# A change to a kernel

A Trainium2 kernel in Tile for eight cores. Each change is traced through the code before it is run; then its result is given, and at the end why.

## The inputs

From the reference program:

~~~python
kernel_name = 'mk_hybrid_d1_jaxref_r8_621e21'
~~~

The reference program's inputs, by name, type and shape, before any split over the cores:

~~~text
L0_attn_a_q: bfloat16 [4, 1024, 128]
L0_attn_a_w_qs: bfloat16 [128, 1024]
L0_attn_a_w_ks: bfloat16 [128, 1024]
L0_attn_a_w_vs: bfloat16 [128, 1024]
L0_attn_a_w_rel_pos_k: bfloat16 [192, 1024]
L0_attn_a_rel_embed_bias: bfloat16 [1, 8, 1, 128]
L0_attn_a_rel_pos_bias: bfloat16 [1, 8, 1, 128]
L0_attn_a_w_out: bfloat16 [1024, 128]
L0_attn_a_b_out: bfloat16 [128]
L0_attn_b_Wq: bfloat16 [128, 128]
L0_attn_b_bq: bfloat16 [128]
L0_attn_b_Wk: bfloat16 [128, 8]
L0_attn_b_bk: bfloat16 [8]
L0_attn_b_Wv: bfloat16 [128, 8]
L0_attn_b_bv: bfloat16 [8]
L0_attn_b_Wo: bfloat16 [128, 128]
L0_attn_b_bo: bfloat16 [128]
L0_ffn_Wg: bfloat16 [8, 128]
L0_ffn_W1: bfloat16 [8, 512, 128]
L0_ffn_b1: bfloat16 [8, 512]
L0_ffn_Wo: bfloat16 [128, 256]
L0_ffn_bo: bfloat16 [128]
~~~

## The kernel

This version passes the check below.

~~~python
import math
import numpy as np
import ml_dtypes
import concourse.bass as bass
from concourse import mybir
BF = mybir.dt.bfloat16
F32 = mybir.dt.float32
U32 = mybir.dt.uint32
I32 = mybir.dt.int32
ALU = mybir.AluOpType
ACTF = mybir.ActivationFunctionType
AX = mybir.AxisListType
CORES = ("core_a", "core_b", "hbm")
UNITS = ((0, 1), (2,), (3,))
UW = 1151
def input_shard_spec():
    return {"L0_attn_a_q": (("core_a", "core_b"), None, None)}
def _features():
    length, n = 1024, 32
    a = np.arange(0, length).astype(np.float64)[:, None]
    half = 2.0 ** np.linspace(3.0, 10.0, n)
    fe = np.exp(-math.log(2.0) / half[None] * a)
    cw = 2.0 ** np.arange(1, n + 1) - 1.0
    fc = (cw[None] > a).astype(np.float64)
    sd = length / (2.0 * n)
    mean = np.linspace(length / n, float(length), n)[None]
    conc = (mean / sd) ** 2
    rate = mean / sd**2
    with np.errstate(divide="ignore"):
        lu = np.where(a > 0, (conc - 1) * np.log(np.maximum(a, 1e-300)), -np.inf) - rate * a
    lnorm = np.vectorize(math.lgamma)(conc) - conc * np.log(rate)
    p = np.exp(lu - lnorm) + 1e-8
    return fe, fc, p / p.max(1, keepdims=True)
def _tables():
    fe, fc, fg = _features()
    v = np.zeros((64, 1024))
    c = np.zeros((96, 64))
    _, _, vt = np.linalg.svd(fe[1:].T, full_matrices=False)
    b = vt[:21]
    s = np.abs(b).max(1, keepdims=True)
    v[0:21, 1:] = b / s
    c[0:32, 0:21] = (fe[1:].T @ b.T) * s[:, 0]
    v[21:30, 1:] = fc[1:, 1:10].T
    c[33:42, 21:30] = np.eye(9)
    v[30, 1:] = 1.0
    c[42:64, 30] = 1.0
    v[31:63, 1:] = fg[1:].T
    c[64:96, 31:63] = np.eye(32)
    v[63, 0] = 1.0
    f0 = np.concatenate([fe[0], fc[0], fg[0]])
    t = np.zeros((128, 2048))
    for col in range(2047):
        d = col - 1023
        if d >= 0:
            t[0:64, col] = v[:, d]
        if d < 0:
            t[64:128, col] = v[:, -d]
    r1 = np.zeros((96, 128))
    r2 = np.zeros((96, 128))
    r1[:, 0:64] = c
    r1[:, 64:128] = c
    r2[:, 0:64] = c
    r2[:, 64:128] = -c
    r1[:, 63] = f0
    r1[:, 127] = f0
    return t, r1, r2
def _bf(a):
    return np.ascontiguousarray(a).astype(ml_dtypes.bfloat16)
class _K:
    pass
def kernel(tc, ins, outs):
    nc = tc.nc
    q_in = ins["L0_attn_a_q"]
    table, r1, r2 = _tables()
    cst = np.zeros((128, 128 + 128 + 128 + 128 + 16 + 8))
    cst[:, 0:128] = np.eye(128)
    cst[0:96, 128:256] = r1
    cst[0:96, 256:384] = r2
    for g in range(4):
        for d in range(8):
            cst[d, 384 + 32 * g + d] = 1.0
    for d in range(8):
        cst[8 + d, 512 + d] = 1.0
    cst[:, 528:536] = np.arange(8)[None]
    tri = (np.arange(128)[:, None] <= np.arange(128)[None]).astype(np.float64)
    masks = np.zeros((2, 128, 2, 128))
    masks[0, :, 0] = tri
    masks[1, :, 0] = 1.0
    masks[1, :, 1] = tri
    cst_d = nc.inline_tensor(_bf(cst), name="cst")
    tab_d = nc.inline_tensor(_bf(table), name="postab")
    msk_d = nc.inline_tensor(_bf(masks), name="masks")
    pid = nc.partition_id()
    par = pid % 2
    bat = pid // 2
    with (
        tc.sbuf_pool(name="wt", bufs=1) as wt,
        tc.sbuf_pool(name="wk", bufs=2) as wk,
        tc.tile_pool(name="dr", bufs=4, space=bass.MemoryType.DRAM) as dr,
    ):
        bal = {"a": 0.0, "d": 0.0}
        phase = {"ps": None, "slots": {}, "turn": {}, "mark": ""}
        def psum_phase(name, slots):
            if phase["ps"] is not None:
                phase["cm"].__exit__(None, None, None)
            phase["cm"] = tc.psum_pool(name=name, bufs=1, reuse_waits="tile")
            phase.update(ps=phase["cm"].__enter__(), slots=slots, turn={})
        def pt_(shape, dt, name, tag):
            banks = phase["slots"][tag]
            if isinstance(banks, int):
                return phase["ps"].tile(shape, dt, name=name, tag=tag, bufs=banks)
            k = phase["turn"].get(tag, 0)
            phase["turn"][tag] = k + 1
            b, bufs = banks[k % len(banks)]
            return phase["ps"].tile(shape, dt, name=name, tag=f"bank{b}_{bufs}_{tag == 'hp'}", bufs=bufs, offset=2048 * b)
        psum_phase("ps0", {"s": 8})
        def pick(n):
            ca, cd = n * 0.833 + 60, n * 1.042 + 70
            if bal["a"] + ca <= bal["d"] + cd:
                bal["a"] += ca
                return "a"
            bal["d"] += cd
            return "d"
        def evac(out, in_, scale=None, bias=None, eng=None):
            n = 1
            for s in in_.shape[1:]:
                n *= s
            e = eng or pick(n)
            if e == "a":
                if bias is None and scale is None:
                    nc.scalar.copy(out, in_)
                else:
                    nc.scalar.activation(
                        out, in_, ACTF.Identity, bias=0.0 if bias is None else bias,
                        scale=1.0 if scale is None else scale,
                    )
            else:
                if bias is None and scale is None:
                    nc.vector.tensor_copy(out, in_)
                elif bias is None:
                    nc.vector.tensor_scalar(out, in_, scale, None, ALU.mult)
                elif scale is None:
                    nc.vector.tensor_scalar(out, in_, bias, None, ALU.add)
                else:
                    nc.vector.tensor_scalar(out, in_, scale, bias, ALU.mult, ALU.add)
        x_k = wt.tile([128, 8, 128], BF, name="x_k")
        nc.sync.dma_start(out=x_k[:], in_=q_in[0].rearrange("(j p) d -> p j d", p=128))
        cst_s = wt.tile([128, 536], BF, name="cst_s")
        nc.scalar.dma_start(out=cst_s[:], in_=cst_d[:, :])
        eye = cst_s[:, 0:128]
        wq = wt.tile([128, 1024], BF, name="wq")
        nc.scalar.dma_start(out=wq[:], in_=ins["L0_attn_a_w_qs"][:, :])
        wkk = wt.tile([128, 1024], BF, name="wkk")
        nc.scalar.dma_start(out=wkk[:], in_=ins["L0_attn_a_w_ks"][:, :])
        wr1 = wt.tile([96, 1024], BF, name="wr1")
        nc.sync.dma_start(out=wr1[:], in_=ins["L0_attn_a_w_rel_pos_k"][0:96, :])
        wr2 = wt.tile([96, 1024], BF, name="wr2")
        nc.sync.dma_start(out=wr2[:], in_=ins["L0_attn_a_w_rel_pos_k"][96:192, :])
        rb = wt.tile([16, 128], BF, name="rb")
        nc.scalar.dma_start(out=rb[0:8, :], in_=ins["L0_attn_a_rel_embed_bias"][0, :, 0, :])
        nc.scalar.dma_start(out=rb[8:16, :], in_=ins["L0_attn_a_rel_pos_bias"][0, :, 0, :])
        tab = wt.tile([128, 1919], BF, name="tab")
        nc.sync.dma_start(out=tab[:], in_=tab_d[:, bass.ds(128 - 128 * par, 1919)])
        wv = wt.tile([128, 1024], BF, name="wv")
        nc.sync.dma_start(out=wv[:], in_=ins["L0_attn_a_w_vs"][:, :])
        wout = wt.tile([128, 8, 128], BF, name="wout")
        nc.sync.dma_start(out=wout[:], in_=ins["L0_attn_a_w_out"][:].rearrange("(h v) d -> v h d", v=128))
        w1 = wt.tile([128, 32, 128], BF, name="w1")
        nc.sync.dma_start(out=w1[:], in_=ins["L0_ffn_W1"][:].rearrange("e (p c) d -> (e p) c d", c=32))
        xn1 = wt.tile([128, 8, 129], BF, name="xn1")
        nc.gpsimd.memset(xn1[:, :, 128:129], 1.0)
        ones8 = wt.tile([8, 128], BF, name="ones8")
        nc.gpsimd.memset(ones8[:], 1.0)
        bqp = wt.tile([128, 4], BF, name="bqp")
        nc.gpsimd.memset(bqp[:], 0.0)
        wqp = wt.tile([128, 4, 4, 32], BF, name="wqp")
        nc.gpsimd.memset(wqp[:], 0.0)
        b1 = wt.tile([128, 32], BF, name="b1")
        nc.gpsimd.dma_start(out=b1[:], in_=ins["L0_ffn_b1"][:].rearrange("e (p c) -> (e p) c", c=32))
        wg = wt.tile([8, 128], BF, name="wg")
        nc.gpsimd.dma_start(out=wg[:], in_=ins["L0_ffn_Wg"][:, :])
        wo = wt.tile([128, 256], BF, name="wo")
        nc.gpsimd.dma_start(out=wo[:], in_=ins["L0_ffn_Wo"][:, :])
        bout = wt.tile([128, 128], BF, name="bout")
        nc.gpsimd.dma_start(out=bout[:], in_=ins["L0_attn_a_b_out"][:].unsqueeze(0).to_broadcast([128, 128]))
        bo = wt.tile([128, 128], BF, name="bo")
        nc.gpsimd.dma_start(out=bo[:], in_=ins["L0_ffn_bo"][:].unsqueeze(0).to_broadcast([128, 128]))
        bwq = wt.tile([128, 128], BF, name="bwq")
        nc.gpsimd.dma_start(out=bwq[:], in_=ins["L0_attn_b_Wq"][:, :])
        bwkv = wt.tile([128, 16], BF, name="bwkv")
        bwo = wt.tile([128, 128], BF, name="bwo")
        nc.gpsimd.dma_start(out=bwo[:], in_=ins["L0_attn_b_Wo"][:, :])
        bbo = wt.tile([128, 128], BF, name="bbo")
        nc.gpsimd.dma_start(out=bbo[:], in_=ins["L0_attn_b_bo"][:].unsqueeze(0).to_broadcast([128, 128]))
        bkv = wt.tile([16, 1], BF, name="bkv")
        with nc.allow_non_contiguous_dma(reason="small operands"):
            nc.gpsimd.dma_start(out=bwkv[:, 0:8], in_=ins["L0_attn_b_Wk"][:, :])
            nc.gpsimd.dma_start(out=bwkv[:, 8:16], in_=ins["L0_attn_b_Wv"][:, :])
            bqv = ins["L0_attn_b_bq"][:].rearrange("(t g d) -> g d t", g=4, d=8)
            for g in range(4):
                nc.gpsimd.dma_start(out=bqp[32 * g : 32 * g + 8, :], in_=bqv[g])
            nc.gpsimd.dma_start(out=bkv[0:8, :], in_=ins["L0_attn_b_bk"][:].unsqueeze(1))
            nc.gpsimd.dma_start(out=bkv[8:16, :], in_=ins["L0_attn_b_bv"][:].unsqueeze(1))
        msk = wt.tile([128, 2, 128], BF, name="msk")
        nc.sync.dma_start(out=msk[:], in_=msk_d[bass.ds(par, 1)].squeeze(0))
        iota8 = wt.tile([128, 8], F32, name="iota8")
        nc.gpsimd.tensor_copy(iota8[:], cst_s[:, 528:536])
        nc.gpsimd.tensor_copy(wqp[:, :, :, 0:8], bwq[:].rearrange("p (t g d) -> p t g d", t=4, g=4))
        bq_s = wt.tile([128, 4], F32, name="bq_s")
        isq8 = 1.0 / math.sqrt(8.0)
        nc.gpsimd.tensor_scalar(bq_s[:], bqp[:], isq8, None, ALU.mult)
        bkv_s = wt.tile([16, 1], F32, name="bkv_s")
        nc.gpsimd.tensor_copy(bkv_s[:], bkv[:])
        def after(later, earlier):
            tc.add_manual_dep(
                later.ins, earlier.ins.name,
                mybir.DependencyInfo(mybir.DependencyClass.NoSync, mybir.DependencyReason.DATA),
                reason="accumulation order in a bank",
            )
        def wk_(shape, dt, name, **kw):
            return wk.tile(shape, dt, name=name + phase["mark"], **kw)
        def rsqrt_dve(rs, v, n):
            ih = wk_([128, 8], I32, name="rq_i")
            a = wk_([128, 8], F32, name="rq_a")
            nc.vector.tensor_scalar(ih[:, 0:n], v.bitcast(I32), 1, None, ALU.logical_shift_right)
            nc.vector.tensor_scalar(rs.bitcast(I32), ih[:, 0:n], -1, 0x5F1FFFF9, ALU.mult, ALU.add)
            for c3, c1 in ((-0.703952253, 1.68191391), (-0.5, 1.5)):
                nc.vector.tensor_tensor(a[:, 0:n], rs, rs, ALU.mult)
                nc.vector.scalar_tensor_tensor(a[:, 0:n], a[:, 0:n], c3, v, ALU.mult, ALU.mult)
                nc.vector.scalar_tensor_tensor(rs, a[:, 0:n], c1, rs, ALU.add, ALU.mult)
        def layernorm(xt, n, out, name):
            st = wk_([128, 8, 6], F32, name="ln_st")
            mv = wk_([128, 8, 2], F32, name="ln_mv")
            rs = wk_([128, 8], F32, name="ln_rs")
            ve = wk_([128, 8], F32, name="ln_ve")
            for i in range(n):
                nc.vector.bn_stats(st[:, i, :], xt[:, i, :])
            for i in range(n):
                nc.vector.bn_aggr(mv[:, i, :], st[:, i, :])
            nc.vector.tensor_scalar(ve[:, 0:n], mv[:, 0:n, 1], 1e-5, None, ALU.add)
            rsqrt_dve(rs[:, 0:n], ve[:, 0:n], n)
            for i in range(n):
                nc.vector.tensor_scalar(
                    out[:, i, :], xt[:, i, :], mv[:, i, 0:1], rs[:, i : i + 1], ALU.subtract, ALU.mult
                )
        def transpose_to(out, xn, n, bias=None, tag="small", eng="d"):
            for j0 in range(0, n, 4):
                m = min(4, n - j0)
                tp = pt_([128, 512], BF, "tp", tag)
                for j in range(m):
                    nc.tensor.transpose(tp[:, j * 128 : (j + 1) * 128], xn[:, j0 + j, :], eye)
                evac(out[:, j0 * 128 : (j0 + m) * 128], tp[:, 0 : m * 128], bias=bias, eng=eng)
        def wtrans(src, name, tag, eng=None):
            dst = wt.tile([128, 8, 128], BF, name=name)
            tp = pt_([128, 1024], BF, "wtp", tag)
            for h in range(8):
                nc.tensor.transpose(tp[:, h * 128 : (h + 1) * 128], src[:, h * 128 : (h + 1) * 128], eye)
            evac(dst[:].rearrange("p h d -> p (h d)"), tp[:], eng=eng)
            return dst
        wqT = wtrans(wq, "wqT", "s", "a")
        wkT = wtrans(wkk, "wkT", "s", "a")
        tp = pt_([128, 16], BF, "rbp", "s")
        nc.tensor.transpose(tp[:], rb[:], eye[0:16, 0:16])
        rbT = wt.tile([128, 16], BF, name="rbT")
        evac(rbT[:], tp[:], eng="a")
        wpmT = wt.tile([128, 8, 128], BF, name="wpmT")
        for h0 in (0, 4):
            tp = pt_([128, 512], F32, "wpp", "s")
            for h in range(4):
                hs = slice((h0 + h) * 128, (h0 + h + 1) * 128)
                o = tp[:, h * 128 : (h + 1) * 128]
                nc.tensor.matmul(o, wr1[:, hs], cst_s[0:96, 128:256], start=True, stop=False)
                nc.tensor.matmul(o, wr2[:, hs], cst_s[0:96, 256:384], start=False, stop=True)
            evac(wpmT[:, h0 : h0 + 4, :].rearrange("p h d -> p (h d)"), tp[:], eng="a")
        scale = 128.0**-0.5
        amat = wt.tile([128, 8, 128], BF, name="amat")
        bmat = wt.tile([128, 8, 128], BF, name="bmat")
        for dst, rhs in ((amat, wkT), (bmat, wpmT)):
            for h0 in (0, 4):
                tp = pt_([128, 512], F32, "abp", "s")
                for h in range(4):
                    nc.tensor.matmul(
                        tp[:, h * 128 : (h + 1) * 128], wqT[:, h0 + h, :], rhs[:, h0 + h, :], start=True, stop=True
                    )
                evac(dst[:, h0 : h0 + 4, :].rearrange("p h d -> p (h d)"), tp[:], scale=scale, eng="a")
        cbp = pt_([128, 16], F32, "cbp", "s")
        for h in range(8):
            nc.tensor.matmul(cbp[:, h : h + 1], wkT[:, h, :], rbT[:, h : h + 1], start=True, stop=True)
            nc.tensor.matmul(cbp[:, 8 + h : 9 + h], wpmT[:, h, :], rbT[:, 8 + h : 9 + h], start=True, stop=True)
        layernorm(x_k, 8, xn1[:, :, 0:128], "k")
        xkT = wt.tile([128, 1024], BF, name="xkT")
        transpose_to(xkT, xn1[:, :, 0:128], 8, tag="s")
        xoT = wt.tile([128, 4, 128], BF, name="xoT")
        xo_inst = nc.vector.tensor_copy(
            xoT[:], xkT[:].rearrange("d (i two m) -> d two i m", two=2, m=128)[:, bass.ds(par, 1)].squeeze(1)
        )
        cb = wt.tile([128, 16], F32, name="cb")
        nc.vector.tensor_copy(cb[:], cbp[:])
        cbb = wt.tile([128, 8], BF, name="cbb")
        nc.vector.tensor_copy(cbb[:], cbp[:, 0:8])
        smx2 = wt.tile([8, 2], F32, name="smx2")
        for c in range(2):
            sp = pt_([8, 512], F32, "shp", "s")
            nc.tensor.matmul(sp[:], cbb[:], xkT[:, c * 512 : (c + 1) * 512], start=True, stop=True)
            nc.vector.reduce_max(smx2[:, c : c + 1], sp[:], axis=AX.X)
        smax = wt.tile([8, 1], F32, name="smax")
        nc.vector.reduce_max(smax[:], smx2[:], axis=AX.X)
        sdg = wt.tile([8, 8], BF, name="sdg")
        nc.vector.tensor_scalar(sdg[:], eye[0:8, 0:8], smax[:, 0:1], -1.0, ALU.mult, ALU.mult)
        tp = pt_([128, 8], F32, "shb", "s")
        nc.tensor.matmul(tp[:], ones8[:], sdg[:], start=True, stop=True)
        nshift = wt.tile([128, 8], F32, name="nshift")
        nc.vector.tensor_copy(nshift[:], tp[:])
        cmat = wt.tile([128, 8, 128], BF, name="cmat")
        w1T = wt.tile([128, 4096], BF, name="w1T")
        woT = wt.tile([128, 2, 128], BF, name="woT")
        wgT = wt.tile([128, 8], BF, name="wgT")
        def late_weights():
            wvT = wtrans(wv, "wvT", "hp")
            for h0 in (0, 4):
                tp = pt_([128, 512], F32, "abp", "hp")
                for h in range(4):
                    nc.tensor.matmul(
                        tp[:, h * 128 : (h + 1) * 128], wvT[:, h0 + h, :], wout[:, h0 + h, :], start=True, stop=True
                    )
                evac(cmat[:, h0 : h0 + 4, :].rearrange("p h d -> p (h d)"), tp[:])
            yield
            rsum = wk_([128, 32], F32, name="rsum", bufs=1)
            beta = wk_([128, 32], F32, name="beta", bufs=1)
            w1s = wk_([128, 32, 128], BF, name="w1s", bufs=1)
            with tc.issue_after(xo_inst.ins):
                for c in range(4):
                    cs = slice(c * 8, c * 8 + 8)
                    nc.vector.reduce_sum(rsum[:, cs], w1[:, cs, :], axis=AX.X)
            nc.gpsimd.tensor_sub(beta[:], b1[:], rsum[:])
            nc.gpsimd.tensor_scalar(beta[:], beta[:], 1.0 / 128.0, None, ALU.mult)
            for c in range(32):
                nc.gpsimd.tensor_scalar(w1s[:, c, :], w1[:, c, :], beta[:, c : c + 1], 1.0, ALU.add, ALU.mult)
            yield
            for c in range(4):
                yield
                yield
                tp = pt_([128, 1024], BF, "w1p", "hp")
                for k in range(8):
                    nc.tensor.transpose(tp[:, k * 128 : (k + 1) * 128], w1s[:, c * 8 + k, :], eye)
                evac(
                    w1T[:].rearrange("d (ea c p) -> d c ea p", ea=16, p=8)[:, c * 8 : c * 8 + 8],
                    tp[:].rearrange("d (c ea p) -> d c ea p", c=8, p=8),
                )
            wo_perm = wk_([128, 2, 16, 8], BF, name="wo_perm", bufs=1)
            nc.gpsimd.tensor_copy(wo_perm[:], wo[:].rearrange("d (p k c) -> d k c p", p=8, k=2))
            tp = pt_([128, 256], BF, "wop", "hp")
            for k in range(2):
                nc.tensor.transpose(tp[:, k * 128 : (k + 1) * 128], wo_perm[:, k].rearrange("d c p -> d (c p)"), eye)
            evac(woT[:].rearrange("p k d -> p (k d)"), tp[:], scale=0.5)
            gs = wk_([8, 1], F32, name="gs", bufs=1)
            with tc.issue_after(xo_inst.ins):
                nc.vector.reduce_sum(gs[:], wg[:], axis=AX.X)
            wgs = wk_([8, 128], BF, name="wgs", bufs=1)
            nc.vector.tensor_scalar(gs[:], gs[:], 1.0 / 128.0, None, ALU.mult)
            nc.vector.tensor_scalar(wgs[:], wg[:], gs[:, 0:1], None, ALU.subtract)
            tp = pt_([128, 8], BF, "wgp", "hp")
            nc.tensor.transpose(tp[:], wgs[:], eye[0:8, 0:8])
            evac(wgT[:], tp[:])
        xres = [wt.tile([128, len(u), 128], F32, name=f"xres{k}") for k, u in enumerate(UNITS)]
        lall = wt.tile([128, 96], F32, name="lall")
        ones = wt.tile([128, 128], BF, name="ones")
        nc.gpsimd.memset(ones[:], 1.0)
        fronts = {}
        yTs = {}
        def a_front(un, h):
            slots = UNITS[un]
            n = len(slots)
            nq = 128 * n
            xo = xoT[:, slots[0] : slots[0] + n, :].rearrange("d s m -> d (s m)")
            zg = pt_([128, 512], F32, "zg", "u")
            nc.tensor.matmul(zg[:, nq : 2 * nq], bmat[:, h, :], xo, start=True, stop=True)
            nc.tensor.matmul(zg[:, 0:nq], amat[:, h, :], xo, start=True, stop=True)
            zT = wk_([128, nq], BF, name=f"zT{n}", bufs=6)
            gT = wk_([128, nq], BF, name=f"gT{n}", bufs=4)
            evac(gT[:], zg[:, nq : 2 * nq], bias=cb[:, 8 + h : 9 + h])
            evac(zT[:], zg[:, 0:nq], bias=cb[:, h : h + 1])
            usk = []
            u_sb = {}
            for s, i in enumerate(slots):
                u_sb[s] = wk_([128, UW], BF, name="u_sb", bufs=6)
                base = 768 - 256 * i
                for c0, c1 in ((0, 384), (384, 768), (768, UW)):
                    up = pt_([128, 512], F32, "up", "u")
                    nc.tensor.matmul(
                        up[:, 0 : c1 - c0], gT[:, s * 128 : (s + 1) * 128], tab[:, base + c0 : base + c1], start=True, stop=True
                    )
                    evac(u_sb[s][:, c0:c1], up[:, 0 : c1 - c0])
            for s in range(n):
                ud = dr.tile([128, UW], BF, name="ud", bufs=10)
                nc.sync.dma_start(out=ud[:], in_=u_sb[s][:])
                uk = wk_([128, 1024], BF, name="uk", bufs=9)
                d = ud[:]
                nc.sync.dma_start(out=uk[:], in_=bass.AP(d.tensor, d.offset + 127, [(UW - 1, 128), (1, 1024)]))
                usk.append(uk)
            fronts[un, h] = (zT, usk)
        def a_back(un, h, safe=False):
            slots = UNITS[un]
            n = len(slots)
            nq = 128 * n
            if h == 0:
                yTs[un] = wk_([128, 8, nq], BF, name=f"yT{un}", bufs=1)
            yT = yTs[un]
            zT, usk = fronts.pop((un, h))
            kpt = 4 // n
            neg = []
            if safe:
                for s in range(n):
                    mx2 = wk_([128, 2], F32, name="s_mx2")
                    for c in range(2):
                        cs = slice(c * 512, (c + 1) * 512)
                        sq = pt_([128, 512], F32, "s_sq", "hp")
                        nc.tensor.matmul(sq[:], zT[:, s * 128 : (s + 1) * 128], xkT[:, cs], start=True, stop=False)
                        nc.tensor.matmul(sq[:], eye, usk[s][:, cs], start=False, stop=True)
                        nc.vector.reduce_max(mx2[:, c : c + 1], sq[:], axis=AX.X)
                    mx1 = wk_([128, 1], F32, name="s_mx1")
                    nc.vector.reduce_max(mx1[:], mx2[:], axis=AX.X)
                    dm = wk_([128, 128], BF, name="s_dm", bufs=4)
                    nc.vector.tensor_scalar(dm[:], eye, mx1[:, 0:1], -1.0, ALU.mult, ALU.mult)
                    neg.append(dm)
            y = pt_([128, n, 256], F32, "y", "y")
            nt = 8 // kpt
            for qd in range(nt):
                st = pt_([128, kpt, nq], F32, "st", "st")
                prev = None
                for k in range(kpt):
                    kb = slice((kpt * qd + k) * 128, (kpt * qd + k + 1) * 128)
                    mm = nc.tensor.matmul(st[:, k, :], xkT[:, kb], zT[:], start=(k == 0), stop=False, skip_group_check=True)
                    if prev is not None:
                        after(mm, prev)
                    prev = mm
                for k in range(kpt):
                    kb = slice((kpt * qd + k) * 128, (kpt * qd + k + 1) * 128)
                    for s in range(n):
                        o = st[:, k, s * 128 : (s + 1) * 128]
                        if safe:
                            nc.tensor.matmul(o, ones[:], neg[s][:], start=False, stop=False, skip_group_check=True)
                        nc.tensor.matmul(
                            o, usk[s][:, kb], eye, start=False, stop=(s == n - 1 and k == kpt - 1), skip_group_check=True
                        )
                pt = wk_([128, kpt, nq], BF, name="pt", bufs=4)
                nc.scalar.activation(pt[:], st[:], ACTF.Exp, bias=0.0 if safe else nshift[:, h : h + 1])
                bal["a"] += 480
                for k in range(kpt):
                    for s in range(n):
                        nc.tensor.matmul(
                            y[:, s, 0:129], pt[:, k, s * 128 : (s + 1) * 128], xn1[:, kpt * qd + k, :],
                            start=(qd == 0 and k == 0 and s == 0), stop=(qd == nt - 1 and k == kpt - 1),
                            skip_group_check=True,
                        )
            ls = lall[:, slots[0] * 8 + h : slots[0] * 8 + h + 8 * (n - 1) + 1 : 8]
            nc.vector.tensor_copy(ls, y[:, :, 128])
            rl = wk_([128, n], F32, name="rl")
            nc.vector.reciprocal(rl[:], ls)
            yn = wk_([128, n, 128], BF, name="yn")
            nc.vector.tensor_tensor(yn[:], y[:, :, 0:128], rl[:].unsqueeze(2).to_broadcast([128, n, 128]), ALU.mult)
            bal["d"] += 180 + 200 * n
            tp = pt_([128, nq], BF, "ytp", "u")
            for s in range(n):
                nc.tensor.transpose(tp[:, s * 128 : (s + 1) * 128], yn[:, s, :], eye)
            evac(yT[:, h, :], tp[:])
        def a_end(un):
            n = len(UNITS[un])
            yT = yTs[un]
            op = pt_([128, n, 128], F32, "op", "u")
            for s in range(n):
                for h in range(8):
                    nc.tensor.matmul(
                        op[:, s, :], yT[:, h, s * 128 : (s + 1) * 128], cmat[:, h, :], start=(h == 0), stop=(h == 7)
                    )
            nc.vector.tensor_tensor(xres[un][:], xres[un][:], op[:], ALU.add)
        def attn_a(look, safe=False):
            todo = [(un, h) for un in range(len(UNITS)) for h in range(8)]
            f = 0
            for t, (un, h) in enumerate(todo):
                while f < len(todo) and sum(len(UNITS[u]) for u, _ in todo[t:f]) < look:
                    a_front(*todo[f])
                    f += 1
                a_back(un, h, safe)
                if h == 7:
                    a_end(un)
                yield un, h
        def ffn(un, last):
            xr = xres[un]
            n = len(UNITS[un])
            xn = wk_([128, n, 128], BF, name="f_xn")
            layernorm(xr, n, xn[:, :, :], "f")
            bal["d"] += 1500 + 700 * n
            yield
            yield
            xT = wk_([128, n * 128], BF, name="f_xT")
            transpose_to(xT, xn[:, :, :], n, bias=1.0)
            yield
            lg = pt_([128, n, 8], F32, "lg", "small")
            for s in range(n):
                nc.tensor.matmul(lg[:, s, :], xT[:, s * 128 : (s + 1) * 128], wgT[:], start=True, stop=True)
            mx = wk_([128, n, 8], F32, name="mx")
            mi = wk_([128, n, 8], U32, name="mi")
            ee = wk_([128, n, 8], F32, name="ee")
            zz = wk_([128, n], F32, name="zz")
            lgs = wk_([128, n, 8], F32, name="lgs")
            nc.vector.tensor_copy(lgs[:], lg[:])
            for s in range(n):
                nc.vector.max(mx[:, s, :], lgs[:, s, :])
            nmx = wk_([128, n], F32, name="nmx")
            nc.vector.tensor_scalar(nmx[:], mx[:, :, 0], -1.0, None, ALU.mult)
            for s in range(n):
                nc.scalar.activation(
                    ee[:, s, :], mx[:, s, :], ACTF.Exp, bias=nmx[:, s : s + 1], accum_out=zz[:, s : s + 1]
                )
                nc.vector.max_index(mi[:, s, :], mx[:, s, :], lgs[:, s, :])
            mif = wk_([128, n, 2], F32, name="mif")
            nc.vector.tensor_copy(mif[:], mi[:, :, 0:2])
            sw = wk_([128, n], F32, name="sw")
            nc.vector.tensor_tensor(sw[:], ee[:, :, 0], ee[:, :, 1], ALU.add)
            den = wk_([128, n], F32, name="den")
            nc.vector.scalar_tensor_tensor(den[:], zz[:], 1e-9, sw[:], ALU.mult, ALU.add)
            cmb = wk_([128, n, 8], F32, name="cmb")
            c2 = wk_([128, n, 8], F32, name="c2")
            dg = wk_([128, n, 8, 128], BF, name="dg", bufs=1)
            for s in range(n):
                nc.vector.tensor_scalar(c2[:, s, :], iota8[:], mif[:, s, 0:1], ee[:, s, 0:1], ALU.is_equal, ALU.mult)
                nc.vector.tensor_scalar(cmb[:, s, :], iota8[:], mif[:, s, 1:2], ee[:, s, 1:2], ALU.is_equal, ALU.mult)
            nc.vector.reciprocal(den[:], den[:])
            nc.vector.tensor_tensor(cmb[:], cmb[:], c2[:], ALU.add)
            wsum = wk_([128, n], F32, name="wsum")
            nc.vector.tensor_tensor(wsum[:], sw[:], den[:], ALU.mult)
            for s in range(n):
                for e in range(8):
                    nc.vector.tensor_scalar(
                        dg[:, s, e, :], eye, cmb[:, s, e : e + 1], den[:, s : s + 1], ALU.mult, ALU.mult
                    )
            for s in range(n):
                bw = wk_([128, 128], F32, name="bw")
                nc.gpsimd.tensor_scalar(bw[:], bo[:], wsum[:, s : s + 1], 0.0, ALU.mult, ALU.add)
                nc.gpsimd.tensor_tensor(xr[:, s, :], xr[:, s, :], bw[:], ALU.add)
            yield
            if last:
                fin = wk_([128, n, 128], BF, name=f"fin{un}", bufs=1)
                fins[un] = fin
            w1v = w1T[:].rearrange("d (e ab c) -> d ab e c", ab=2, c=256)
            bal["d"] += 1500 + 1600 * n
            def up(s, ep):
                ab = [pt_([128, 2, 256], F32, "hh", "half") for _ in range(2)]
                for k in (0, 1):
                    nc.tensor.matmul(
                        ab[k][:], xT[:, s * 128 : (s + 1) * 128], w1v[:, 1 - k, 2 * ep : 2 * ep + 2, :], start=True, stop=True
                    )
                th = wk_([128, 2, 256], BF, name="th", bufs=3)
                nc.scalar.activation(th[:], ab[0][:], ACTF.Tanh, scale=0.5)
                gg = wk_([128, 2, 256], BF, name="gg", bufs=3)
                nc.vector.scalar_tensor_tensor(gg[:], th[:], 1.0, ab[1][:], ALU.add, ALU.mult)
                bal["d"] += 620
                bal["a"] += 490
                return gg
            gg = up(0, 0)
            for s in range(n):
                gc = pt_([128, 2, 128], F32, "gc", "acc")
                for ep in range(4):
                    yield
                    cur = gg
                    if ep < 3 or s + 1 < n:
                        gg = up(s + (ep + 1) // 4, (ep + 1) % 4)
                    for e in range(2):
                        for c in range(2):
                            nc.tensor.matmul(
                                gc[:, c, :], cur[:, e, c * 128 : (c + 1) * 128], dg[:, s, 2 * ep + e, :],
                                start=(ep == 0 and e == 0 and c == 0), stop=(ep == 3 and e == 1),
                                skip_group_check=True,
                            )
                gcs = wk_([128, 2, 128], BF, name="gcs")
                evac(gcs[:], gc[:])
                yield
                outp = pt_([128, 128], F32, "fo", "small")
                for c in range(2):
                    nc.tensor.matmul(outp[:], gcs[:, c, :], woT[:, c, :], start=(c == 0), stop=(c == 1))
                nc.vector.tensor_tensor(fin[:, s, :] if last else xr[:, s, :], xr[:, s, :], outp[:], ALU.add)
            yield
        kT4 = [wt.tile([128, 256], BF, name=f"kT4_{i}") for i in range(4)]
        v1 = [wt.tile([128, 2, 9], BF, name=f"v1_{i}") for i in range(4)]
        for i in range(4):
            nc.gpsimd.memset(v1[i][:], 1.0)
        qTs = {}
        fins = {}
        everys = {}
        def b_proj(un):
            slots = UNITS[un]
            n = len(slots)
            nq = 128 * n
            xn = wk_([128, n, 128], BF, name="f_xn")
            layernorm(xres[un], n, xn[:, :, :], "b")
            bal["d"] += 1500 + 700 * n
            yield
            yield
            xT = wk_([128, nq], BF, name="b_xT")
            transpose_to(xT, xn[:, :, :], n)
            yield
            kp = pt_([16, nq], F32, "kp", "small")
            nc.tensor.matmul(kp[:], bwkv[:], xT[:], start=True, stop=True)
            kv = wk_([16, nq], BF, name="kv")
            nc.vector.tensor_scalar(kv[:], kp[:], bkv_s[:, 0:1], None, ALU.add)
            every = wk_([16, 8, nq], BF, name="every", bufs=1)
            with tc.collective(replica_groups=[list(range(8))], shared_outs=[every[:]], sems=1) as cc:
                (recv,) = cc.sems
                inc = cc.remote_dma_broadcast_einops(every[:], kv[:], remote_sem=recv, repeat="R p f -> S p R f")
                cc.wait_inc(recv, inc, acquire=[every[:]])
            yield
            qT = wt.tile([128, 4, nq], BF, name=f"qT{un}")
            qTs[un] = qT
            for t in range(4):
                qp = pt_([128, nq], F32, "qp", "small")
                nc.tensor.matmul(qp[:], wqp[:, t].rearrange("p g d -> p (g d)"), xT[:], start=True, stop=True)
                evac(qT[:, t, :], qp[:], scale=isq8, bias=bq_s[:, t : t + 1])
            nc.vector.tensor_tensor(
                xres[un][:], xres[un][:], bbo[:].unsqueeze(1).to_broadcast([128, n, 128]), ALU.add
            )
            everys[un] = every
            yield
        def b_kv(un):
            slots = UNITS[un]
            nq = 128 * len(slots)
            every = everys.pop(un)
            kvT = wk_([16, 2 * nq], BF, name="kvT")
            nc.vector.tensor_copy(
                kvT[:].rearrange("c (s p m) -> c p s m", p=2, m=128),
                every[:].rearrange("c (b p) (s m) -> c b p s m", p=2, m=128)[:, bass.ds(bat, 1)].squeeze(1),
            )
            for s, i in enumerate(slots):
                kp2 = pt_([128, 256], F32, "kp2", "small")
                nc.tensor.matmul(kp2[:], cst_s[0:16, 384:512], kvT[:, s * 256 : s * 256 + 256], start=True, stop=True)
                evac(kT4[i][:], kp2[:])
                vp = pt_([128, 2, 8], F32, "vp", "small")
                for k in range(2):
                    c0 = s * 256 + k * 128
                    nc.tensor.matmul(vp[:, k, :], kvT[:, c0 : c0 + 128], cst_s[0:16, 512:520], start=True, stop=True)
                nc.vector.tensor_copy(v1[i][:, :, 0:8], vp[:])
        def b_kv_once(un):
            if un in everys:
                b_kv(un)
        def attn_b(un, safe=False):
            qT = qTs[un]
            for s, i in enumerate(UNITS[un]):
                if safe:
                    b_kv_once(un)
                    neg = b_neg_max(qT, s, i)
                acc = pt_([128, 16, 9], F32, "acc", "acc")
                def scores(j, a):
                    b_kv_once(next(u for u, sl in enumerate(UNITS) if j // 2 in sl))
                    whole = pt_([128, 2, 4, 128], F32, "bst", "hp")
                    st = [whole[:, 0], whole[:, 1]]
                    for g in range(2):
                        r = slice(32 * (2 * a + g), 32 * (2 * a + g) + 8)
                        nc.tensor.matmul(
                            st[g], kT4[j // 2][r, (j % 2) * 128 : (j % 2) * 128 + 128],
                            qT[r, :, s * 128 : (s + 1) * 128], start=True, stop=not safe, skip_group_check=True,
                        )
                    if safe:
                        for g in range(2):
                            nc.tensor.matmul(
                                st[g], ones[:], neg[:, 2 * a + g, :, :], start=False, stop=(j < 2 * i),
                                skip_group_check=True,
                            )
                            if j >= 2 * i:
                                nc.tensor.matmul(
                                    st[g], eye, nmask[:, j - 2 * i, :].unsqueeze(1).to_broadcast([128, 4, 128]),
                                    start=False, stop=True, skip_group_check=True,
                                )
                    pt = wk_([128, 2, 4, 128], BF, name="bpt", bufs=3)
                    nc.scalar.activation(pt[:], whole[:], ACTF.Exp)
                    bal["a"] += 910
                    if j >= 2 * i and not safe:
                        nc.vector.tensor_tensor(
                            pt[:], pt[:], msk[:, j - 2 * i, :].unsqueeze(1).unsqueeze(1).to_broadcast([128, 2, 4, 128]),
                            ALU.mult,
                        )
                        bal["d"] += 600
                    return pt
                pairs = [(j, a) for j in range(2 * i + 2) for a in range(2)]
                nxt = scores(*pairs[0])
                for k, (j, a) in enumerate(pairs):
                    yield
                    pt = nxt
                    if k + 1 < len(pairs):
                        nxt = scores(*pairs[k + 1])
                    for g in range(2):
                        for t in range(4):
                            nc.tensor.matmul(
                                acc[:, 4 * t + 2 * a + g, :], pt[:, g, t, :], v1[j // 2][:, j % 2, :],
                                start=(j == 0 and a == 0 and g == 0 and t == 0), stop=(j == 2 * i + 1),
                                skip_group_check=True,
                            )
                nc.vector.tensor_copy(lall[:, 32 + 16 * i : 48 + 16 * i], acc[:, :, 8])
                rl = wk_([128, 16], F32, name="brl")
                nc.vector.reciprocal(rl[:], acc[:, :, 8])
                at = wk_([128, 16, 8], BF, name="bat")
                nc.vector.tensor_tensor(
                    at[:], acc[:, :, 0:8], rl[:].unsqueeze(2).to_broadcast([128, 16, 8]), ALU.mult
                )
                yield
                tp = pt_([128, 128], BF, "btp", "small")
                nc.tensor.transpose(tp[:], at[:].rearrange("p h d -> p (h d)"), eye)
                aT = wk_([128, 128], BF, name="baT")
                evac(aT[:], tp[:])
                yield
                op = pt_([128, 128], F32, "bop", "small")
                nc.tensor.matmul(op[:], aT[:], bwo[:], start=True, stop=True)
                nc.vector.tensor_tensor(xres[un][:, s, :], xres[un][:, s, :], op[:], ALU.add)
                yield
        def gather(un):
            slots = UNITS[un]
            fin = fins[un]
            n = len(slots)
            allx = wt.tile([128, 8, 128 * n], BF, name=f"allx{un}")
            f2 = fin[:].rearrange("p s d -> p (s d)")
            with tc.collective(replica_groups=[list(range(8))], shared_outs=[allx[:]], sems=1) as cc:
                (recv,) = cc.sems
                inc = cc.remote_dma_broadcast_einops(allx[:], f2, remote_sem=recv, repeat="R p f -> S p R f")
                cc.wait_inc(recv, inc, acquire=[allx[:]])
            for b in range(4):
                dst = outs[0][b].rearrange("(i two m) d -> i m two d", two=2, m=128)
                for s, i in enumerate(slots):
                    nc.sync.dma_start(out=dst[i], in_=allx[:, 2 * b : 2 * b + 2, s * 128 : (s + 1) * 128])
            yield
        def chain(*gens):
            for g in gens:
                yield from g
        def run(g):
            for _ in g:
                pass
        def weave(main, side, per, finish=True):
            acc = 0.0
            for _ in main:
                acc += per
                while acc >= 1.0:
                    next(side, None)
                    acc -= 1.0
            if finish:
                run(side)
        for un, u in enumerate(UNITS):
            n = len(u)
            nc.gpsimd.tensor_tensor(
                xres[un][:],
                x_k[:, 2 * u[0] : 2 * u[0] + 2 * n, :].rearrange("p (s two) d -> p two s d", two=2)[:, bass.ds(par, 1)].squeeze(1),
                bout[:].unsqueeze(1).to_broadcast([128, n, 128]), ALU.add
            )
        def part(g, un):
            for u, h in g:
                yield
                if u == un and h == 7:
                    return
        def urgent(g):
            while True:
                phase.update(slots=URGENT, mark="_u")
                with tc.high_priority(offset=100000):
                    try:
                        next(g)
                    except StopIteration:
                        return
                    finally:
                        phase.update(slots=FILL, mark="")
                yield
        MAIN = {
            "u": ((0, 2),), "st": ((2, 2),), "y": ((4, 1),), "hp": ((5, 1),), "half": ((5, 2),), "acc": ((7, 1),),
            "small": ((7, 1),),
        }
        FILL = {"hp": ((5, 1),), "half": ((5, 2),), "acc": ((7, 1),), "small": ((0, 1),)}
        URGENT = {"hp": ((2, 1),), "half": ((2, 2),), "acc": ((4, 1),), "small": ((1, 1),)}
        psum_phase("ps1", MAIN)
        main = attn_a(6)
        weave(part(main, 0), late_weights(), 1.5)
        fill = chain(
            ffn(0, False), b_proj(0), attn_b(0), ffn(1, False), b_proj(1), ffn(0, True), attn_b(1), gather(0),
            ffn(1, True), gather(1),
        )
        weave(part(main, 1), fill, 2.5, False)
        weave(part(main, 2), fill, 3.0, False)
        phase.update(slots=FILL)
        weave(urgent(chain(ffn(2, False), b_proj(2), attn_b(2))), fill, 1.2, False)
        weave(urgent(ffn(2, True)), fill, 1.5)
        run(urgent(gather(2)))
        phase["cm"].__exit__(None, None, None)
~~~

## The check

Each version is built for the chip and then run in the instruction-level simulator with its race detector on. The run must end, and the outputs must be finite and agree with the reference within bounds. A version can fail by a data race, a semaphore race, a deadlock, NaN or inf, wrong values, a read of memory that it has not written, or a refusal by the build. The simulator fills memory that was never written with NaN and refuses most reads of bytes that still belong to an earlier tile. Tile gives a tile its slot at its first write; tiles of one tag take their slots in the order in which the code first writes them, while other ready work may be reordered; a deadlock over slots is found when the kernel is built.

## Change 1, to the kernel above

~~~diff
--- before.py
+++ after.py
@@ -291,30 +291,19 @@
         xkT = wt.tile([128, 1024], BF, name="xkT")
         transpose_to(xkT, xn1[:, :, 0:128], 8, tag="s")
         xoT = wt.tile([128, 4, 128], BF, name="xoT")
-        xo_inst = nc.vector.tensor_copy(
+        nc.vector.tensor_copy(
             xoT[:], xkT[:].rearrange("d (i two m) -> d two i m", two=2, m=128)[:, bass.ds(par, 1)].squeeze(1)
         )
         cb = wt.tile([128, 16], F32, name="cb")
         nc.vector.tensor_copy(cb[:], cbp[:])
         cbb = wt.tile([128, 8], BF, name="cbb")
         nc.vector.tensor_copy(cbb[:], cbp[:, 0:8])
-        smx2 = wt.tile([8, 2], F32, name="smx2")
-        for c in range(2):
-            sp = pt_([8, 512], F32, "shp", "s")
-            nc.tensor.matmul(sp[:], cbb[:], xkT[:, c * 512 : (c + 1) * 512], start=True, stop=True)
-            nc.vector.reduce_max(smx2[:, c : c + 1], sp[:], axis=AX.X)
-        smax = wt.tile([8, 1], F32, name="smax")
-        nc.vector.reduce_max(smax[:], smx2[:], axis=AX.X)
-        sdg = wt.tile([8, 8], BF, name="sdg")
-        nc.vector.tensor_scalar(sdg[:], eye[0:8, 0:8], smax[:, 0:1], -1.0, ALU.mult, ALU.mult)
-        tp = pt_([128, 8], F32, "shb", "s")
-        nc.tensor.matmul(tp[:], ones8[:], sdg[:], start=True, stop=True)
         nshift = wt.tile([128, 8], F32, name="nshift")
-        nc.vector.tensor_copy(nshift[:], tp[:])
         cmat = wt.tile([128, 8, 128], BF, name="cmat")
         w1T = wt.tile([128, 4096], BF, name="w1T")
         woT = wt.tile([128, 2, 128], BF, name="woT")
         wgT = wt.tile([128, 8], BF, name="wgT")
+        anchor = {}
         def late_weights():
             wvT = wtrans(wv, "wvT", "hp")
             for h0 in (0, 4):
@@ -328,7 +317,7 @@
             rsum = wk_([128, 32], F32, name="rsum", bufs=1)
             beta = wk_([128, 32], F32, name="beta", bufs=1)
             w1s = wk_([128, 32, 128], BF, name="w1s", bufs=1)
-            with tc.issue_after(xo_inst.ins):
+            with tc.issue_after(anchor[0, 0].ins):
                 for c in range(4):
                     cs = slice(c * 8, c * 8 + 8)
                     nc.vector.reduce_sum(rsum[:, cs], w1[:, cs, :], axis=AX.X)
@@ -354,7 +343,7 @@
                 nc.tensor.transpose(tp[:, k * 128 : (k + 1) * 128], wo_perm[:, k].rearrange("d c p -> d (c p)"), eye)
             evac(woT[:].rearrange("p k d -> p (k d)"), tp[:], scale=0.5)
             gs = wk_([8, 1], F32, name="gs", bufs=1)
-            with tc.issue_after(xo_inst.ins):
+            with tc.issue_after(anchor[0, 0].ins):
                 nc.vector.reduce_sum(gs[:], wg[:], axis=AX.X)
             wgs = wk_([8, 128], BF, name="wgs", bufs=1)
             nc.vector.tensor_scalar(gs[:], gs[:], 1.0 / 128.0, None, ALU.mult)
@@ -458,7 +447,7 @@
             rl = wk_([128, n], F32, name="rl")
             nc.vector.reciprocal(rl[:], ls)
             yn = wk_([128, n, 128], BF, name="yn")
-            nc.vector.tensor_tensor(yn[:], y[:, :, 0:128], rl[:].unsqueeze(2).to_broadcast([128, n, 128]), ALU.mult)
+            anchor[un, h] = nc.vector.tensor_tensor(yn[:], y[:, :, 0:128], rl[:].unsqueeze(2).to_broadcast([128, n, 128]), ALU.mult)
             bal["d"] += 180 + 200 * n
             tp = pt_([128, nq], BF, "ytp", "u")
             for s in range(n):
@@ -474,6 +463,19 @@
                         op[:, s, :], yT[:, h, s * 128 : (s + 1) * 128], cmat[:, h, :], start=(h == 0), stop=(h == 7)
                     )
             nc.vector.tensor_tensor(xres[un][:], xres[un][:], op[:], ALU.add)
+        def shift():
+            smx2 = wt.tile([8, 2], F32, name="smx2")
+            for c in range(2):
+                sp = pt_([8, 512], F32, "shp", "st")
+                nc.tensor.matmul(sp[:], cbb[:], xkT[:, c * 512 : (c + 1) * 512], start=True, stop=True)
+                nc.vector.reduce_max(smx2[:, c : c + 1], sp[:], axis=AX.X)
+            smax = wt.tile([8, 1], F32, name="smax")
+            nc.vector.reduce_max(smax[:], smx2[:], axis=AX.X)
+            sdg = wt.tile([8, 8], BF, name="sdg")
+            nc.vector.tensor_scalar(sdg[:], eye[0:8, 0:8], smax[:, 0:1], -1.0, ALU.mult, ALU.mult)
+            tp = pt_([128, 8], F32, "shb", "acc")
+            nc.tensor.matmul(tp[:], ones8[:], sdg[:], start=True, stop=True)
+            nc.vector.tensor_copy(nshift[:], tp[:])
         def attn_a(look, safe=False):
             todo = [(un, h) for un in range(len(UNITS)) for h in range(8)]
             f = 0
@@ -481,6 +483,8 @@
                 while f < len(todo) and sum(len(UNITS[u]) for u, _ in todo[t:f]) < look:
                     a_front(*todo[f])
                     f += 1
+                    if f == 1 and not safe:
+                        shift()
                 a_back(un, h, safe)
                 if h == 7:
                     a_end(un)
@@ -558,6 +562,18 @@
                 bal["d"] += 620
                 bal["a"] += 490
                 return gg
+            def up1(s, e):
+                ab = pt_([128, 2, 256], F32, "hh1", "one")
+                nc.tensor.matmul(ab[:], xT[:, s * 128 : (s + 1) * 128], w1v[:, :, e, :], start=True, stop=True)
+                th = wk_([128, 256], BF, name="th1", bufs=3)
+                nc.scalar.activation(th[:], ab[:, 1], ACTF.Tanh, scale=0.5)
+                gg = wk_([128, 256], BF, name="gg1", bufs=3)
+                nc.vector.scalar_tensor_tensor(gg[:], th[:], 1.0, ab[:, 0], ALU.add, ALU.mult)
+                bal["d"] += 350
+                bal["a"] += 280
+                return gg
+            if "one" in phase["slots"]:
+                up = lambda s, ep: [up1(s, 2 * ep), up1(s, 2 * ep + 1)]
             gg = up(0, 0)
             for s in range(n):
                 gc = pt_([128, 2, 128], F32, "gc", "acc")
@@ -567,9 +583,10 @@
                     if ep < 3 or s + 1 < n:
                         gg = up(s + (ep + 1) // 4, (ep + 1) % 4)
                     for e in range(2):
+                        ge = cur[e] if isinstance(cur, list) else cur[:, e]
                         for c in range(2):
                             nc.tensor.matmul(
-                                gc[:, c, :], cur[:, e, c * 128 : (c + 1) * 128], dg[:, s, 2 * ep + e, :],
+                                gc[:, c, :], ge[:, c * 128 : (c + 1) * 128], dg[:, s, 2 * ep + e, :],
                                 start=(ep == 0 and e == 0 and c == 0), stop=(ep == 3 and e == 1),
                                 skip_group_check=True,
                             )
@@ -732,6 +749,16 @@
         def run(g):
             for _ in g:
                 pass
+        def both(x, y):
+            live = [x, y]
+            while live:
+                for g in list(live):
+                    try:
+                        next(g)
+                    except StopIteration:
+                        live.remove(g)
+                        continue
+                    yield
         def weave(main, side, per, finish=True):
             acc = 0.0
             for _ in main:
@@ -753,34 +780,40 @@
                 yield
                 if u == un and h == 7:
                     return
-        def urgent(g):
+        def stream(g, slots, mark, offset):
             while True:
-                phase.update(slots=URGENT, mark="_u")
-                with tc.high_priority(offset=100000):
-                    try:
+                old = {k: phase[k] for k in ("slots", "mark")}
+                phase.update(slots=slots, mark=mark)
+                try:
+                    if offset:
+                        with tc.high_priority(offset=offset):
+                            next(g)
+                    else:
                         next(g)
-                    except StopIteration:
-                        return
-                    finally:
-                        phase.update(slots=FILL, mark="")
+                except StopIteration:
+                    return
+                finally:
+                    phase.update(old)
                 yield
         MAIN = {
             "u": ((0, 2),), "st": ((2, 2),), "y": ((4, 1),), "hp": ((5, 1),), "half": ((5, 2),), "acc": ((7, 1),),
             "small": ((7, 1),),
         }
-        FILL = {"hp": ((5, 1),), "half": ((5, 2),), "acc": ((7, 1),), "small": ((0, 1),)}
-        URGENT = {"hp": ((2, 1),), "half": ((2, 2),), "acc": ((4, 1),), "small": ((1, 1),)}
+        A = {"hp": ((2, 1),), "half": ((2, 2),), "acc": ((4, 1),), "small": ((4, 1),)}
+        B = {"hp": ((5, 1),), "half": ((5, 2),), "acc": ((7, 1),), "small": ((7, 1),)}
+        C = {"one": ((0, 1),), "acc": ((1, 1),), "small": ((1, 1),)}
         psum_phase("ps1", MAIN)
         main = attn_a(6)
         weave(part(main, 0), late_weights(), 1.5)
-        fill = chain(
-            ffn(0, False), b_proj(0), attn_b(0), ffn(1, False), b_proj(1), ffn(0, True), attn_b(1), gather(0),
-            ffn(1, True), gather(1),
-        )
-        weave(part(main, 1), fill, 2.5, False)
-        weave(part(main, 2), fill, 3.0, False)
-        phase.update(slots=FILL)
-        weave(urgent(chain(ffn(2, False), b_proj(2), attn_b(2))), fill, 1.2, False)
-        weave(urgent(ffn(2, True)), fill, 1.5)
-        run(urgent(gather(2)))
+        b = stream(chain(ffn(0, False), b_proj(0), ffn(1, False), b_proj(1), attn_b(0)), B, "", 0)
+        weave(part(main, 1), b, 2.5, False)
+        weave(part(main, 2), b, 3.0, False)
+        a = stream(chain(ffn(2, False), b_proj(2)), A, "_a", 100000)
+        weave(a, b, 1.2)
+        b = stream(attn_b(1), B, "", 0)
+        c = stream(chain(ffn(0, True), gather(0), ffn(1, True), gather(1)), C, "_c", 0)
+        weave(stream(attn_b(2), A, "_a", 100000), both(b, c), 2.0, False)
+        run(b)
+        weave(stream(ffn(2, True), A, "_a", 100000), c, 1.5)
+        run(stream(gather(2), A, "_a", 100000))
         phase["cm"].__exit__(None, None, None)
~~~

### Trace

1. Hunks in order.
 - Prologue: `xo_inst` goes. The `smx2`/`smax`/`sdg`/`nshift` computation leaves phase `ps0` (tag `s`), and `anchor = {}` appears.
 - `late_weights`: two `issue_after` blocks now name `anchor[0, 0]`.
 - `a_back`: the `yn` product is stored as `anchor[un, h]`.
 - `shift()`: PSUM tags `st` and `acc`; called in `attn_a` when `f == 1`.
 - `ffn`: `up1` with PSUM tag `one`, SBUF names `th1` and `gg1`; `ge` picks list or slice.
 - `both`, and `stream` instead of `urgent`.
 - Slot maps A (banks 2-4), B (banks 5-7), C (banks 0-1), marks `_a`, `""`, `_c`, and a new order of generators.

2. `anchor[0, 0]`: does it exist when read? `weave` first advances `part(main, 0)`, which runs three fronts and `a_back(0, 0)`, so the entry is set. Only then does `next(side)` run, and the read lies after the first `yield` of `late_weights`. The instruction is on `nc.vector`, like the `reduce_sum` ordered behind it, and its inputs (`y`, `rl`) do not depend on `rsum` or `gs`. No cycle; closed.

3. `shift()`: who writes `nshift` before the Exp? Trip t=0: `a_front(0,0)`, f=1, `shift()`, two more fronts, `a_back(0,0)`. The copy into `nshift` precedes the first `bias=nshift[:, h : h + 1]` in the code. `cbb` and `xkT` are written in the prologue. `sp` is [8,512] F32, 2048 bytes, one bank of the two at `st`. `shb` is 32 bytes in bank 7, where nothing else is live yet. A matmul output fills at most one bank, and VectorE may read PSUM, per the Trainium skill's PSUM page. Closed.

4. `up1`: the moving operand `w1v[:, :, e, :]` is 2 x 256 = 512 columns, one bank. The old `ab[0]` (tanh) took `w1v[:, 1]` and `ab[1]` took `w1v[:, 0]`; the new code takes tanh of `ab[:, 1]` and multiplies by `ab[:, 0]`. Same values. `gg1` has 3 slots while the code writes a fourth tile before the matmuls on `cur[0]`. Can that block? The fourth waits for tile 1's release, which needs only the `gc` matmuls on tile 1, and these need nothing from the fourth. They are ready work that may go ahead. Closed.

5. Order of streams through `xres`. `attn_b(1)` yields 12 pairs + 3 = 15 times. `ffn(0, True)` yields 2 + 1 + 1 + 2*5 + 1 = 15 times and `gather(0)` once, so `ffn(1, True)` starts at c's 17th step. `both` alternates, so all 15 steps of b have been written by then. The read of `xres[1]` follows its last update. Closed.

6. `every` has one slot per mark, and `b_proj(1)` now comes before `attn_b(0)`, so the second `every` is first written in the code before `b_kv(0)` reads the first. Is that a deadlock? The reader is the VectorE copy into `kvT`; it needs only the first `every` and a `kvT` slot, and no PSUM. It can be moved ahead of the second broadcast, which releases the slot. Nothing printed makes it wait for the second broadcast, so no cycle follows from the printed lines.

7. SBUF total, rows rounded to 32 bytes. `wt`: 77,568. `wk` for attention A, late weights and the unmarked layernorm: 63,328. Mark `""`: ffn 15,488 + `b_xT`/`kv`/`every` 6,144 + `kvT` 2,048 + `attn_b` 7,296 = 30,976. Mark `_a`: 768 + 12,032 + 3,072 + 1,024 + 7,296 + 256 = 24,448. Mark `_c`: 768 + 9,344 + 3,072 + 768 = 13,952. Sum 210,272, against about 208 KiB = 212,992 usable by the Trainium skill's SBUF page. It fits by about 2,500 bytes, so space is tight but not the fault.

8. Slot maps. A has `"acc": ((4, 1),), "small": ((4, 1),)`. `pt_` builds `tag=f"bank{b}_{bufs}_{tag == 'hp'}"`, so both become `bank4_1_False`, one slot at offset 8192. B does the same on bank 7 and C on bank 1. The earlier URGENT map had `acc` on bank 4 and `small` on bank 1; FILL had them on 7 and 0. Question: is a `small` tile ever needed while an `acc` tile is live in the same stream?
 - `ffn`: `lg` is read before `gc` is written. `gc` is evacuated into `gcs` before `outp`, and the next `gc` follows the read of `outp`. No overlap.
 - `attn_b(0)` in B: the first `scores` call runs `b_kv_once(0)`, whose `kp2` and `vp` come before the first `acc` matmul. For i=0 and i=1, j reaches at most 3, so only unit 0 is asked for. `btp` and `bop` come after the reads of `acc`. No overlap.

9. `attn_b(2)` in A: UNITS[2] = (3,), so i=3, j=0..7 and 16 pairs. k=0: after `scores(0,1)`, the `acc` matmuls with `start=(j == 0 and a == 0 and g == 0 and t == 0)` make `acc`'s first write and take bank 4. `acc` is next read at `nc.vector.tensor_copy(lall[...], acc[:, :, 8])`, after k=15.
 Middle trip k=11: `nxt = scores(6, 0)`. `b_kv_once` is given unit 2, because 6 // 2 = 3. `everys[2]` was set by `b_proj(2)` and popped by nobody, so `b_kv(2)` runs here: `kp2 = pt_([128, 256], F32, "kp2", "small")`, tag `bank4_1_False`.
 `kp2` is first written after `acc` in the code, so it must wait until `acc` is released. `acc` is released only after the matmuls of j=6 and j=7. Those need `pt` from `scores(6, 0)`, which reads `kT4[3]`, which `evac(kT4[i][:], kp2[:])` writes from `kp2`.
 `kp2` waits for `acc`, and `acc` waits for `kp2`. Reordering cannot undo it: first writes within a tag keep code order, and every link is a data dependence.

10. The same for unit 1. `everys[1]` is still present after `weave(a, b, 1.2)`, since `attn_b(0)` asks only for unit 0. Whichever of `attn_b(2)` (A) and `attn_b(1)` (B) reaches j=4 first calls `b_kv(1)` at its k=7, with its own `acc` already in bank 4 or bank 7. A second cycle of the same form arises there.

11. Weighing. The cycle over bank 4 holds on every schedule and comes from the slot maps alone; the unit 1 cycle adds to it. Both concern slots, so the build's scheduler should find no order and stop before anything is simulated. The `every` reuse and the tight SBUF sum are lesser risks. The forecast is a deadlock over a PSUM slot, found when the kernel is built.

Verdict before the run: it deadlocks (chance of passing: 3 in 100).

### Result

The version deadlocked.

~~~text
concourse.bass_interp.DeadlockException: Deadlock detected!
Tile kp2_3382 (needed by I-3383, InstMatmult from kernel.py::652) is waiting for a slot of tag 'bank4_1_False' of pool 'ps1' (bufs=1); all of that tag's slots are held by acc_3041.
If the tiles on a line above must be live at the same time, raise bufs= for their tag or give some of them another tag.
If tiles on the same bytes must be live at the same time, give one of them other bytes, for example with offset= or a larger ring window.
Core 0, ins I-3384, InstTensorCopy from kernel.py::139 deadlocked waiting for instruction I-3383, InstMatmult from kernel.py::652 to complete in instruction I-3384
Core 0, ins I-3386, InstMatmult from kernel.py::657 deadlocked waiting for instruction I-3383, InstMatmult from kernel.py::652 to start in instruction I-3386
Core 0, ins I-3387, InstMatmult from kernel.py::657 deadlocked waiting for instruction I-3383, InstMatmult from kernel.py::652 to start in instruction I-3387
Core 0, ins I-3387, InstMatmult from kernel.py::657 deadlocked waiting for instruction I-3386, InstMatmult from kernel.py::657 to start in instruction I-3387
Core 0, ins I-3388, InstTensorCopy from kernel.py::658 deadlocked waiting for instruction I-3387, InstMatmult from kernel.py::657 to complete in instruction I-3388
Core 0, ins I-3388, InstTensorCopy from kernel.py::658 deadlocked waiting for instruction I-3386, InstMatmult from kernel.py::657 to complete in instruction I-3388
Core 0, ins I-3388, InstTensorCopy from kernel.py::658 deadlocked waiting for instruction I-3383, InstMatmult from kernel.py::652 to start in instruction I-3388
Core 0, ins I-3390, InstMatmult from kernel.py::675 deadlocked waiting for instruction I-3384, InstTensorCopy from kernel.py::139 to complete in instruction I-3390
Core 0, ins I-3391, InstMatmult from kernel.py::675 deadlocked waiting for instruction I-3384, InstTensorCopy from kernel.py::139 to complete in instruction I-3391
[cut]
~~~

## Trying a fix

Steps 9 and 10 found it: kp2_3382, needed by I-3383 (line 652), waits on 'bank4_1_False', held by acc_3041. The first such kp2 in stream A is unit 1's at k=7, so likely that one. Every b_kv that attn_b needs must precede its acc.

~~~diff
--- before.py
+++ after.py
@@ -662,11 +662,11 @@
         def attn_b(un, safe=False):
             qT = qTs[un]
+            for u in range(un + 1):
+                b_kv_once(u)
             for s, i in enumerate(UNITS[un]):
                 if safe:
-                    b_kv_once(un)
                     neg = b_neg_max(qT, s, i)
                 acc = pt_([128, 16, 9], F32, "acc", "acc")
                 def scores(j, a):
-                    b_kv_once(next(u for u, sl in enumerate(UNITS) if j // 2 in sl))
                     whole = pt_([128, 2, 4, 128], F32, "bst", "hp")
                     st = [whole[:, 0], whole[:, 1]]
~~~

Units 0 to un cover every j up to 2 * i + 1. attn_b(2) now runs b_kv(1) and b_kv(2) before its acc takes bank 4, and attn_b(1) finds both done. Both entries of everys are set by then, no tile or tag is added, and the yields stay the same. What remains is what the deadlock may have hidden: the reuse of every across collectives, and stream C, neither of which was simulated. Chance of passing: 85 in 100.

The patched version passed the check.

The run confirms that the slot deadlock is gone and that `every` and stream C pass in the simulator; the patched version was not run on a chip. It cures the fault. It gives up building unit 2's, and in `attn_b(2)` unit 1's, `kT4` and `v1` only when first asked for. The cause's "must precede its acc" is too strong: `kp2` and `vp` in another bank would also do, if no holder of their slot there needs their result. Other bytes of `acc`'s own bank would not do. Their matmuls have `start=True`, which by the Trainium skill's PSUM page clears the written-bits of the whole bank, so `acc`'s next matmuls would overwrite its partial sums.

## Why change 1 failed

A tile that is first written while its slot is held must not be needed by the work that releases that slot. The rule rests on the slot map, on `pt_`, which builds one tag from bank, bufs and whether the tag is `hp`, and on the message.

Before the change URGENT and FILL kept `acc` and `small` on different banks. MAIN let them share bank 7, but `attn_b(0)` called `b_kv(0)` before its first `acc` write, and `attn_b(1)` began after the switch to FILL.

On a chip. The build stops while the instructions are being ordered, so no program exists and nothing reaches a chip.

The trace in hindsight. The forecast was right, and step 9 decided it, with the tag and holder the message prints. Step 10 allowed that unit 1's `b_kv` could be met first. The message leaves the unit open, but the code settles it: `weave` advances `attn_b(2)` before `attn_b(1)`, so unit 1's call comes in A, at k=7, before unit 2's at k=11.

Step 5's count holds: for i=2 there are 2*2+2 = 6 values of j, times 2, 12 pairs, so `attn_b(1)` yields 15 times, and `ffn(0, True)` also recounts to 15.

Step 7's near-limit SBUF sum and step 6's `every` reuse did not stop the patched version, which keeps both. Step 4's `gg1` ring likewise.

To carry over. When a change makes two kinds of tile share slots, check whether a new tile can wait for a slot whose holder is released only by work that needs the new tile's result. A helper called lazily in the middle of an accumulation, as here, is one place to look.
